# A change to a kernel

A Trainium2 kernel in raw Bass. Each change is traced through the code before it is run; then its result is given, and at the end why.

## The reference

~~~python
import numpy as np
import jax
import jax.numpy as jnp
def _softmax(x, axis=-1):
    return jax.nn.softmax(x, axis=axis)
def _gelu(x):
    return jax.nn.gelu(x, approximate=True)
def _silu(x):
    return jax.nn.silu(x)
def _sigmoid(x):
    return jax.nn.sigmoid(x)
def _layernorm(x, axis=-1, eps=1e-05):
    m = jnp.mean(x, axis=axis, keepdims=True)
    v = jnp.var(x, axis=axis, keepdims=True)
    return (x - m) / jnp.sqrt(v + eps)
def _scatter_add(tgt, idx, src, axis=0):
    return tgt.at[idx].add(src)
def _segment_sum(src, seg, n):
    return jax.ops.segment_sum(src, seg, n)
kernel_name = 'mk_rec_standalone_d1_rec_r8_76b491'
def setup_inputs(seed: int=0):
    np.random.seed(seed)
    _w = jnp.asarray
    def _rec_inputs():
        import jax
        import jax.numpy as jnp
        _rk = jax.random.key(seed)
        r_x = -9.80646e-05 + 1.00041 * jax.random.normal(jax.random.fold_in(_rk, 1), (512, 256), jnp.float32)
        return r_x
    r_x = _rec_inputs()
    def _L0_rec_setup():
        import jax, jax.numpy as jnp
        import numpy as np
        N_FEATURES = 256
        K_DIM = 16
        BATCH = 256
        key = jax.random.key(seed)
        k1, k2, k3 = jax.random.split(key, 3)
        x = jax.random.normal(k1, (BATCH, N_FEATURES), dtype=jnp.float32)
        w = jax.random.normal(k2, (N_FEATURES,), dtype=jnp.float32)
        v = jax.random.normal(k3, (N_FEATURES, K_DIM), dtype=jnp.float32)
        return {'x': x, 'w': w, 'v': v}
    _L0_rec_all = _L0_rec_setup()
    _L0_rec_in = {k: v for k, v in _L0_rec_all.items() if k in ('w', 'v')}
    del _L0_rec_all
    return {'r_x': r_x, 'L0_rec_w': _L0_rec_in['w'], 'L0_rec_v': _L0_rec_in['v']}
def reference(r_x, L0_rec_w, L0_rec_v):
    import jax
    import jax.numpy as jnp
    def _L0_rec_ref(x, w, v):
        import jax, jax.numpy as jnp
        import numpy as np
        N_FEATURES = 256
        K_DIM = 16
        BATCH = 256
        linear = w * x
        vv = v @ v.T
        inter = jnp.einsum('bi,bj,ij->bij', x, x, vv)
        B = x.shape[0]
        return jnp.concatenate([linear, inter.reshape(B, -1)], axis=1)
    y = _L0_rec_ref(r_x, L0_rec_w, L0_rec_v)
    return y
_drawn_inputs = setup_inputs
def setup_inputs(seed=0):
    import zlib
    import numpy as np
    out = dict(_drawn_inputs(seed))
    spreads = {}
    factors = {'L0_rec_w': 3.971}
    for name, (base, spread) in spreads.items():
        noise = np.random.default_rng([zlib.crc32(name.encode()), seed]).standard_normal(out[name].shape)
        drawn = base * np.exp(spread * noise) if base else spread * noise
        out[name] = jnp.asarray(drawn.astype(out[name].dtype))
    for name, factor in factors.items():
        out[name] = (out[name] * factor).astype(out[name].dtype)
    return out
~~~

## The kernel

This version passes the check below.

~~~python
import concourse.bass as bass
from concourse import mybir
from contextlib import ExitStack
def pairwise_interactions(nc: bass.Bass, x: bass.AP, w: bass.AP, v: bass.AP, out: bass.AP):
    fp32 = mybir.dt.float32
    ALU = mybir.AluOpType
    ACT = mybir.ActivationFunctionType
    P = 128
    B, F = x.shape
    K = v.shape[1]
    H = F // P
    CHUNK = 32
    CHUNKS = B // CHUNK
    ROWS = B // P
    BANKS = 8
    DMA = 16
    SLOTS = 4
    PAD = 32
    FOUR = P // PAD
    HEADS = 8
    HEAD_STEPS = FOUR + 1
    HEAD_EACH = FOUR // 2
    PER_HEAD = CHUNK // FOUR
    HEAD_BATCHES = HEADS * FOUR
    PAIRS = FOUR // 2
    HALVED = 1
    TURN_AT = 3
    SCALES_AT = (5, 6)
    LINEAR_AT = 7
    TILE = 64
    TILES = P // TILE
    BLOCK = TILE // K
    SET = BLOCK * TILES
    SETS = 2
    GROUP = SETS * SET
    GROUPS = (B - HEAD_BATCHES) // GROUP
    RUN = 8
    RUNS = F // RUN
    STORES = SETS * TILES
    ROUND = 4
    FULL = GROUPS // ROUND * ROUND
    WIDE = SETS * F
    UNITS = RUN // 2
    PAIR = 2
    MID = 4
    PLACES = UNITS * TILES + 1
    MADE = HEADS * FOUR
    MOVED = HALVED + HEADS * HEAD_EACH
    WARMING = 5
    linear_out = out[:, 0:F]
    inter_out = out[:, F:F + F * F]
    ctx = ExitStack()
    with ctx:
        def sb(name, shape, dt=fp32):
            return ctx.enter_context(nc.sbuf_tensor(name, shape, dt))
        def sem(name):
            return ctx.enter_context(nc.semaphore(name))
        x_head = sb("x_head", [CHUNK, F])
        x_sets = sb("x_sets", [CHUNK, (B - HEAD_BATCHES) // CHUNK, F])
        x_rows = sb("x_rows", [P, ROWS, F])
        x_steps = sb("x_steps", [P, RUN, RUNS, ROWS])
        w_rows = sb("w_rows", [P, F])
        linear = sb("linear", [P, ROWS, F])
        ident = sb("ident", [P, P])
        v_sb = sb("v_sb", [P, H, K])
        head_pick = sb("head_pick", [CHUNK, PER_HEAD, P])
        head_v = sb("head_v", [P, H, FOUR, PAD])
        head_vT = sb("head_vT", [P, F])
        zeros = sb("zeros", [P, P])
        x_pair = sb("x_pair", [P, PAIRS, F])
        pair_sides = sb("pair_sides", [P, PAIRS, F])
        sides = [sb(f"sides{n}", [P, F]) for n in range(2)]
        pick = sb("pick", [CHUNK, ROUND, P])
        block_mask = sb("block_mask", [P, BLOCK])
        v_wide = sb("v_wide", [P, H, SET, K])
        vT = sb("vT", [P, F])
        fixed = sb("fixed", [P, RUN, RUNS, BLOCK])
        scales = sb("scales", [P, RUN, B // BLOCK])
        moving = [sb(f"moving{n}", [P, SETS, F]) for n in range(2)]
        inter = sb("inter", [P, SLOTS, SETS, TILES, RUN * F])
        banks = ctx.enter_context(nc.psum_tensor("banks", [P, BANKS, H, F], fp32))
        bank = [banks[:, n, :, :] for n in range(BANKS)]
        FIRST_SPREAD, FIRST_HALVES, FIRST_WHOLE, HEAD_TURNED = bank[0], bank[1:5], bank[5:7], bank[7]
        FIRST_STEPS = BANKS - 1
        def head_bank(n, pos):
            return bank[(FIRST_STEPS + HEAD_STEPS * (n - 1) + pos) % BANKS]
        def turned_bank(n):
            return head_bank(n + 1, 2)
        def head_out(n):
            at = n % STORES
            return inter[:, n // STORES, at // TILES, at % TILES, :].rearrange("p (e f) -> p e f", e=FOUR)
        def act_count(n, o):
            return o + 1 if n == 0 and o < 2 else HALVED + n * HEAD_EACH + o // 2 + 1
        def dve_count(n, o):
            return o + 1 if n == 0 and o < 2 else HALVED + n * HEAD_EACH + o // 2 + 1
        def load_pair(engine, k, j):
            rows = (H if k == 0 else 1) * PAD
            engine.dma_start(x_pair[j * rows:(j + 1) * rows, k, :],
                             x[2 * k + j:2 * k + j + 1, :].to_broadcast([rows, F])).then_inc(x_pair_loaded[k], DMA)
        def pair_at(i, place):
            n = (1 + PLACES * i + place) % (BANKS // PAIR)
            return banks[:, PAIR * n:PAIR * (n + 1), :, :]
        def place_of(u, h):
            return TILES * u + h + (1 if u >= UNITS // 2 else 0)
        def act_units(m, u):
            return MOVED + m * UNITS + u + 1
        def dve_units(m, u):
            return MOVED + m * UNITS + u + 1
        def four(m, s, h):
            c, g = chunk_of(m, s)
            return (HEAD_BATCHES + c * CHUNK + g * SET) // BLOCK + h
        def chunk_of(m, s):
            return (m // ROUND * SETS + s, m % ROUND) if m < FULL else (FULL // ROUND * SETS, (m - FULL) * SETS + s)
        def slot_of(m):
            return (HEADS // STORES + m) % SLOTS
        def slot_uses(m):
            return (HEADS // STORES + m) // SLOTS
        idle_zeroed = sem("idle_zeroed")
        v_zeroed = sem("v_zeroed")
        v_repeated = sem("v_repeated")
        v_loaded = sem("v_loaded")
        w_loaded = sem("w_loaded")
        x_pair_loaded = [sem(f"x_pair_loaded{n}") for n in range(PAIRS)]
        x_first_loaded = sem("x_first_loaded")
        x_sets_loaded = sem("x_sets_loaded")
        x_rows_loaded = sem("x_rows_loaded")
        ident_zeroed = sem("ident_zeroed")
        ident_ready = sem("ident_ready")
        head_pick_zeroed = sem("head_pick_zeroed")
        picks_zeroed = sem("picks_zeroed")
        head_pick_ready = sem("head_pick_ready")
        pick_ready = sem("pick_ready")
        mask_step = sem("mask_step")
        mask_ready = sem("mask_ready")
        head_turned = sem("head_turned")
        head_vT_ready = sem("head_vT_ready")
        v_wide_ready = sem("v_wide_ready")
        turned = sem("turned")
        vT_ready = sem("vT_ready")
        fixed_ready = sem("fixed_ready")
        x_steps_ready = sem("x_steps_ready")
        scales_turned = sem("scales_turned")
        scales_ready = sem("scales_ready")
        head_spread = sem("head_spread")
        pair_sides_ready = sem("pair_sides_ready")
        head_sides_ready = sem("head_sides_ready")
        spread = sem("spread")
        sides_ready = sem("sides_ready")
        made = sem("made")
        act_moved = sem("act_moved")
        dve_moved = sem("dve_moved")
        stored = [sem(f"stored{j}") for j in range(SLOTS)]
        early_stored = sem("early_stored")
        linear_made = sem("linear_made")
        linear_stored = sem("linear_stored")
        block = ctx.enter_context(nc.Block())
        @block.sync
        def _(sp):
            sp.dma_start(v_sb[:, :, :], v.rearrange("(h p) k -> p h k", p=P)).then_inc(v_loaded, DMA)
            load_pair(sp, 0, 1)
            load_pair(sp, 1, 1)
            sp.dma_start(x_rows[:, :, :], x.rearrange("(p c) f -> p c f", c=ROWS)).then_inc(x_rows_loaded, DMA)
            sp.dma_start(x_sets[:, :, :],
                         x[HEAD_BATCHES:B, :].rearrange("(n p) f -> p n f", p=CHUNK)).then_inc(x_sets_loaded, DMA)
            def store_head(n, e0, e1, done):
                rows = inter_out[n * FOUR + e0:n * FOUR + e1, :]
                sp.dma_start(rows.rearrange("b (p f) -> p b f", p=P), head_out(n)[:, e0:e1, :]).then_inc(done, DMA)
            for j in range(2):
                sp.wait_ge(act_moved, act_count(0, j))
                sp.wait_ge(dve_moved, dve_count(0, j))
                store_head(0, j, j + 1, early_stored)
            sp.wait_ge(act_moved, act_count(0, 2))
            store_head(0, 2, 3, early_stored)
            sp.wait_ge(dve_moved, dve_count(0, 3))
            store_head(0, 3, 4, stored[0])
            sp.wait_ge(act_moved, act_count(1, 0))
            sp.wait_ge(dve_moved, dve_count(1, 1))
            store_head(1, 0, 2, early_stored)
            sp.wait_ge(act_moved, act_count(1, 2))
            sp.wait_ge(dve_moved, dve_count(1, 3))
            store_head(1, 2, 4, stored[0])
            for n in range(2, HEADS):
                sp.wait_ge(act_moved, act_count(n, 2))
                sp.wait_ge(dve_moved, dve_count(n, 3))
                store_head(n, 0, FOUR, stored[n // STORES])
                if n == LINEAR_AT:
                    sp.wait_ge(linear_made, 1)
                    sp.dma_start(linear_out.rearrange("(p c) f -> p c f", c=ROWS), linear[:, :, :]).then_inc(linear_stored, DMA)
            for m in range(GROUPS):
                for h in range(TILES):
                    if h == 0:
                        sp.wait_ge(dve_moved, dve_units(m, UNITS - 1))
                    else:
                        sp.wait_ge(act_moved, act_units(m, UNITS - 1))
                    for s in range(SETS):
                        b = four(m, s, h) * BLOCK
                        sp.dma_start(inter_out[b:b + BLOCK, :].rearrange("b (q f) -> q b f", q=RUNS),
                                     inter[:, slot_of(m), s, h, :]).then_inc(stored[slot_of(m)], DMA)
            sp.wait_ge(linear_stored, DMA)
            sp.wait_ge(early_stored, 4 * DMA)
            for i in range(SLOTS):
                sp.wait_ge(stored[i], STORES * DMA * (slot_uses(GROUPS - 1) + 1))
        @block.gpsimd
        def _(pool):
            pool.memset(ident[:, :], 0.0).then_inc(ident_zeroed, 1)
            pool.wait_ge(ident_zeroed, 1)
            pool.affine_select(out=ident[:, :], in_=ident[:, :], compare_op=ALU.not_equal, fill=1.0,
                               base=0, pattern=[[-1, P]], channel_multiplier=1).then_inc(ident_ready, 1)
            pool.memset(head_pick[:, 1, :], 0.0).then_inc(ident_zeroed, 1)
            pool.wait_ge(ident_zeroed, 2)
            for g0, g1 in ((1, 2), (2, PER_HEAD)):
                if g0 == 2:
                    pool.wait_ge(head_pick_zeroed, 1)
                    pool.wait_ge(v_repeated, 1)
                columns = head_pick[:, g0:g1, :].rearrange("p g (e k) -> p (g e) k", k=PAD)
                pool.affine_select(out=columns, in_=columns, compare_op=ALU.not_equal, fill=1.0, base=-FOUR * g0,
                                   pattern=[[-1, (g1 - g0) * FOUR], [0, PAD]],
                                   channel_multiplier=1).then_inc(head_pick_ready, 1)
            pool.memset(pick[:, :, :], 0.0).then_inc(picks_zeroed, 1)
            pool.memset(block_mask[:, :], 1.0).then_inc(picks_zeroed, 1)
            pool.wait_ge(v_loaded, DMA)
            pool.tensor_copy(v_wide[:, :, :, :], v_sb[:, :, :].rearrange("p h (a k) -> p h a k", a=1)
                             .to_broadcast([P, H, SET, K])).then_inc(v_wide_ready, 1)
            pool.wait_ge(picks_zeroed, 1)
            columns = pick[:, :, :].rearrange("p g (e k) -> p (g e) k", k=K)
            pool.affine_select(out=columns, in_=columns, compare_op=ALU.not_equal, fill=1.0,
                               base=0, pattern=[[-1, CHUNK], [0, K]],
                               channel_multiplier=1).then_inc(pick_ready, 1)
            pool.wait_ge(picks_zeroed, 2)
            for h in range(TILES):
                rows = block_mask[h * TILE:(h + 1) * TILE, :]
                pool.affine_select(out=rows, in_=rows, compare_op=ALU.is_ge, fill=0.0, base=0,
                                   pattern=[[-K, BLOCK]], channel_multiplier=1).then_inc(mask_step, 1)
                pool.wait_ge(mask_step, h + 1)
                pool.affine_select(out=rows, in_=rows, compare_op=ALU.is_ge, fill=0.0, base=K - 1,
                                   pattern=[[K, BLOCK]], channel_multiplier=-1).then_inc(mask_ready, 1)
            pool.wait_ge(mask_ready, TILES)
            pool.wait_ge(x_rows_loaded, DMA)
            pool.tensor_copy(x_steps[:, :, :, :], x_rows[:, :, :].rearrange("p c (q t) -> p t q c", t=RUN)).then_inc(x_steps_ready, 1)
            pool.wait_ge(vT_ready, 1)
            pool.tensor_tensor(fixed[:, :, :, :],
                               vT[:, :].rearrange("p (q t a) -> p t q a", t=RUN, a=1).to_broadcast([P, RUN, RUNS, BLOCK]),
                               block_mask[:, :].rearrange("p (a b c) -> p a b c", a=1, b=1)
                               .to_broadcast([P, RUN, RUNS, BLOCK]),
                               ALU.mult).then_inc(fixed_ready, 1)
            pool.wait_ge(w_loaded, DMA)
            pool.tensor_tensor(linear[:, :, :], x_rows[:, :, :],
                               w_rows[:, :].rearrange("p (a f) -> p a f", a=1).to_broadcast([P, ROWS, F]),
                               ALU.mult).then_inc(linear_made, 1)
        @block.tensor
        def _(pe):
            def spread_head(n, to):
                pe.matmul(to, head_pick[:, n, :], x_head[:, :],
                          start=True, stop=True).then_inc(head_spread, 1)
            def make_first_pair():
                pe.wait_ge(pair_sides_ready, 1)
                for e in range(FOUR):
                    rows, t = slice(e * PAD, (e + 1) * PAD), e % H
                    mm = pe.matmul(FIRST_HALVES[e][:, 0, :], pair_sides[rows, 0, t::H], pair_sides[rows, 0, :],
                                   start=True, stop=True)
                    if t == H - 1:
                        mm.then_inc(made, 1)
            def make_second_pair():
                pe.wait_ge(pair_sides_ready, 2)
                for t in range(H):
                    for e in range(2):
                        rows = slice(e * PAD, (e + 1) * PAD)
                        mm = pe.matmul(FIRST_WHOLE[e][:, t, :], pair_sides[rows, 1, t::H], pair_sides[rows, 1, :],
                                       start=True, stop=True)
                        if t == H - 1:
                            mm.then_inc(made, 1)
            def head_group(n):
                if n == 1:
                    pe.wait_ge(head_vT_ready, 1)
                else:
                    pe.wait_ge(dve_moved, dve_count(n - 2, 1))
                if n < HEADS - 1:
                    if n == 1:
                        pe.wait_ge(head_pick_ready, 2)
                    spread_head(n + 1, head_bank(n, 0)[:, 0, :])
                else:
                    pe.wait_ge(pick_ready, 1)
                    pe.wait_ge(x_sets_loaded, DMA)
                    pe.matmul(head_bank(n, 0).rearrange("p s f -> p (s f)"), pick[:, 0, :],
                              x_sets[:, 0:SETS, :].rearrange("p s f -> p (s f)"), start=True, stop=True).then_inc(spread, 1)
                pe.wait_ge(head_sides_ready, n)
                for t in range(H):
                    for e in range(FOUR):
                        if t == 0:
                            if e == 0 and n >= 2:
                                pe.wait_ge(act_moved, act_count(n - 2, 2))
                            if e == 1 and n >= 2:
                                pe.wait_ge(dve_moved, dve_count(n - 2, 3))
                            if e == 1 and n == TURN_AT + 1:
                                pe.wait_ge(vT_ready, 1)
                            if e == 1 and n - 1 in SCALES_AT:
                                pe.wait_ge(scales_ready, SCALES_AT.index(n - 1) + 1)
                            if e == 1 and n == 1:
                                pe.wait_ge(act_moved, act_count(0, 0))
                            if e == 2 and n == 1:
                                pe.wait_ge(dve_moved, dve_count(0, 0))
                            if e == 3 and n == 1:
                                pe.wait_ge(act_moved, act_count(0, 1))
                            if e == 3 and n >= 2:
                                pe.wait_ge(act_moved, act_count(n - 1, 0))
                        rows = slice(e * PAD, (e + 1) * PAD)
                        mm = pe.matmul(head_bank(n, 1 + e)[:, t, :], sides[n % 2][rows, t::H], sides[n % 2][rows, :],
                                       start=True, stop=True)
                        if t == H - 1:
                            mm.then_inc(made, 1)
            def spread_next(m):
                to = pair_at(m % ROUND, MID)[:, 0, :, :]
                c, g = chunk_of(m + 1, 0)
                if m + 1 < FULL:
                    mm = pe.matmul(to.rearrange("p s f -> p (s f)"), pick[:, g, :],
                                   x_sets[:, c:c + SETS, :].rearrange("p s f -> p (s f)"), start=True, stop=True)
                else:
                    for s in range(SETS):
                        mm = pe.matmul(to[:, s, :], pick[:, g + s, :], x_sets[:, c, :], start=True, stop=True)
                mm.then_inc(spread, 1)
            def make_step(i, u, n, h):
                rows = slice(h * TILE, (h + 1) * TILE)
                mm = pe.matmul(pair_at(i, place_of(u, h))[:, n, :, :].rearrange("p s f -> p (s f)"),
                               fixed[rows, PAIR * u + n, :, :].rearrange("p q c -> p (q c)"),
                               moving[i % 2][rows, :, :].rearrange("p s f -> p (s f)"), start=True, stop=True)
                if n == PAIR - 1:
                    mm.then_inc(made, 1)
            def make_group(m):
                i = m % ROUND
                pe.wait_ge(dve_moved, dve_units(m - 1, 2))
                make_step(i, 0, 0, 0)
                pe.wait_ge(act_moved, act_units(m - 1, 2))
                make_step(i, 0, 0, 1)
                make_step(i, 0, 1, 0)
                make_step(i, 0, 1, 1)
                pe.wait_ge(dve_moved, dve_units(m - 1, 3))
                make_step(i, 1, 0, 0)
                pe.wait_ge(act_moved, act_units(m - 1, 3))
                make_step(i, 1, 0, 1)
                make_step(i, 1, 1, 0)
                make_step(i, 1, 1, 1)
                pe.wait_ge(dve_moved, dve_units(m, 0))
                if m < GROUPS - 1:
                    spread_next(m)
                pe.wait_ge(act_moved, act_units(m, 0))
                make_step(i, 2, 0, 0)
                pe.wait_ge(dve_moved, dve_units(m, 1))
                make_step(i, 2, 0, 1)
                make_step(i, 2, 1, 0)
                make_step(i, 2, 1, 1)
                pe.wait_ge(act_moved, act_units(m, 1))
                make_step(i, 3, 0, 0)
                if m < GROUPS - 1:
                    pe.wait_ge(sides_ready, m + 2)
                make_step(i, 3, 0, 1)
                make_step(i, 3, 1, 0)
                make_step(i, 3, 1, 1)
            pe.wait_ge(idle_zeroed, 1)
            for n in range(WARMING):
                pe.matmul(FIRST_WHOLE[1][:, 0, 0:P], zeros[:, :], zeros[:, :], start=True, stop=True)
            pe.wait_ge(ident_ready, 1)
            pe.wait_ge(v_repeated, 1)
            for h in range(H):
                tr = pe.transpose(HEAD_TURNED[:, 0, h * P:(h + 1) * P],
                                  head_v[:, h, :, :].rearrange("p e k -> p (e k)"), ident[:, :])
            tr.then_inc(head_turned, 1)
            pe.wait_ge(head_pick_ready, 1)
            pe.wait_ge(x_first_loaded, DMA)
            spread_head(1, FIRST_SPREAD[:, 0, :])
            make_first_pair()
            make_second_pair()
            for n in range(1, HEADS):
                head_group(n)
                if n == TURN_AT:
                    pe.wait_ge(v_wide_ready, 1)
                    pe.wait_ge(dve_moved, dve_count(n - 1, 3))
                    for h in range(H):
                        tr = pe.transpose(turned_bank(n)[:, 0, h * P:(h + 1) * P],
                                          v_wide[:, h, :, :].rearrange("p e k -> p (e k)"), ident[:, :])
                    tr.then_inc(turned, 1)
                if n in SCALES_AT:
                    pe.wait_ge(x_steps_ready, 1)
                    pe.wait_ge(dve_moved, dve_count(n - 1, 3))
                    for k in range(RUN // 2):
                        t = SCALES_AT.index(n) * (RUN // 2) + k
                        tr = pe.transpose(turned_bank(n).rearrange("p h (a b) -> p (h a) b", b=P)[:, k, :],
                                          x_steps[:, t, :, :].rearrange("p q c -> p (q c)"), ident[:, :])
                    tr.then_inc(scales_turned, 1)
            pe.wait_ge(act_moved, act_count(HEADS - 2, 2))
            pe.wait_ge(dve_moved, dve_count(HEADS - 2, 3))
            pe.wait_ge(sides_ready, 1)
            pe.wait_ge(fixed_ready, 1)
            for m in range(GROUPS):
                make_group(m)
        @block.scalar
        def _(act):
            load_pair(act, 0, 0)
            load_pair(act, 1, 0)
            act.dma_start(x_head[:, :], x[0:CHUNK, :]).then_inc(x_first_loaded, DMA)
            act.dma_start(w_rows[:, :], w.rearrange("(a f) -> a f", a=1).to_broadcast([P, F])).then_inc(w_loaded, DMA)
            for j in range(2):
                act.wait_ge(made, j + 1)
                act.activation(head_out(0)[:, j, 0:F], FIRST_HALVES[2 * j][:, 0, :], ACT.Copy).then_inc(act_moved, 1)
            act.wait_ge(made, 3)
            act.activation(head_out(0)[:, 2, :], FIRST_WHOLE[0][:, :, :].rearrange("p t f -> p (t f)"),
                           ACT.Copy).then_inc(act_moved, 1)
            for n in range(1, HEADS):
                for e in (0, 2):
                    act.wait_ge(made, n * FOUR + (e + 1))
                    act.activation(head_out(n)[:, e, :], head_bank(n, 1 + e)[:, :, :].rearrange("p t f -> p (t f)"),
                                   ACT.Copy).then_inc(act_moved, 1)
                if n == TURN_AT:
                    act.wait_ge(turned, 1)
                    act.activation(vT[:, :], turned_bank(n)[:, 0, :], ACT.Copy).then_inc(vT_ready, 1)
                if n in SCALES_AT:
                    k = SCALES_AT.index(n)
                    act.wait_ge(scales_turned, k + 1)
                    act.activation(scales[:, k * (RUN // 2):(k + 1) * (RUN // 2), :].rearrange("p t g -> p (t g)"),
                                   turned_bank(n).rearrange("p h f -> p (h f)"), ACT.Copy).then_inc(scales_ready, 1)
            act.wait_ge(scales_ready, len(SCALES_AT))
            for m in range(GROUPS):
                if m == SLOTS - HEADS // STORES:
                    act.wait_ge(early_stored, 4 * DMA)
                if slot_uses(m) > 0:
                    act.wait_ge(stored[slot_of(m)], slot_uses(m) * (STORES * DMA))
                for u in range(UNITS):
                    act.wait_ge(made, MADE + (m * UNITS + u) * TILES + 2)
                    for n in range(PAIR):
                        t = PAIR * u + n
                        for s in range(SETS):
                            move = act.activation(inter[:, slot_of(m), s, 1, t * F:(t + 1) * F],
                                                  pair_at(m % ROUND, place_of(u, 1))[:, n, s, :], ACT.Copy,
                                                  scale=scales[:, t, four(m, s, 1):four(m, s, 1) + 1])
                    move.then_inc(act_moved, 1)
        @block.vector
        def _(dve):
            dve.memset(zeros[:, :], 0.0).then_inc(idle_zeroed, 1)
            dve.memset(head_v[:, :, :, :], 0.0).then_inc(v_zeroed, 1)
            dve.memset(head_pick[:, 2:PER_HEAD, :], 0.0).then_inc(head_pick_zeroed, 1)
            dve.wait_ge(v_zeroed, 1)
            dve.wait_ge(v_loaded, DMA)
            dve.tensor_copy(head_v[:, :, :, 0:K], v_sb[:, :, :].rearrange("p h (a k) -> p h a k", a=1)
                            .to_broadcast([P, H, FOUR, K])).then_inc(v_repeated, 1)
            dve.wait_ge(head_turned, 1)
            for k in range(PAIRS):
                dve.wait_ge(x_pair_loaded[k], 2 * DMA)
                rows = slice(0, P if k == 0 else 2 * PAD)
                dve.tensor_tensor(pair_sides[rows, k, :], HEAD_TURNED[rows, 0, :], x_pair[rows, k, :],
                                  ALU.mult).then_inc(pair_sides_ready, 1)
            dve.tensor_copy(head_vT[:, :], HEAD_TURNED[:, 0, :]).then_inc(head_vT_ready, 1)
            def make_sides(spread_x, n):
                dve.tensor_tensor(moving[n][:, :, :], spread_x,
                                  vT[:, :].rearrange("p (a f) -> p a f", a=1).to_broadcast([P, SETS, F]),
                                  ALU.mult).then_inc(sides_ready, 1)
            dve.wait_ge(head_vT_ready, 1)
            dve.wait_ge(head_spread, 1)
            dve.tensor_tensor(sides[1][:, :], FIRST_SPREAD[:, 0, :], head_vT[:, :], ALU.mult).then_inc(head_sides_ready, 1)
            for j in range(2):
                dve.wait_ge(made, j + 1)
                dve.tensor_copy(head_out(0)[:, j, F:2 * F], FIRST_HALVES[2 * j + 1][:, 0, :]).then_inc(dve_moved, 1)
            dve.wait_ge(made, 4)
            dve.tensor_copy(head_out(0)[:, 3, :], FIRST_WHOLE[1][:, :, :].rearrange("p t f -> p (t f)")).then_inc(dve_moved, 1)
            for n in range(1, HEADS):
                if n >= 2:
                    dve.wait_ge(made, n * FOUR)
                if n < HEADS - 1:
                    dve.wait_ge(head_spread, n + 1)
                    dve.tensor_tensor(sides[(n + 1) % 2][:, :], head_bank(n, 0)[:, 0, :], head_vT[:, :],
                                      ALU.mult).then_inc(head_sides_ready, 1)
                else:
                    dve.wait_ge(vT_ready, 1)
                    dve.wait_ge(spread, 1)
                    make_sides(head_bank(n, 0), 0)
                for e in (1, 3):
                    dve.wait_ge(made, n * FOUR + (e + 1))
                    dve.tensor_copy(head_out(n)[:, e, :],
                                    head_bank(n, 1 + e)[:, :, :].rearrange("p t f -> p (t f)")).then_inc(dve_moved, 1)
            dve.wait_ge(scales_ready, len(SCALES_AT))
            for m in range(GROUPS):
                if m == SLOTS - HEADS // STORES:
                    dve.wait_ge(early_stored, 4 * DMA)
                if slot_uses(m) > 0:
                    dve.wait_ge(stored[slot_of(m)], slot_uses(m) * (STORES * DMA))
                for u in range(UNITS):
                    if u == UNITS // 2 and m < GROUPS - 1:
                        dve.wait_ge(spread, m + 2)
                        make_sides(pair_at(m % ROUND, MID)[:, 0, :, :], (m + 1) % 2)
                    dve.wait_ge(made, MADE + (m * UNITS + u) * TILES + 1)
                    t, g, step = PAIR * u, four(m, 0, 0), four(m, 1, 0) - four(m, 0, 0)
                    dve.tensor_tensor(inter[:, slot_of(m), :, 0, t * F:(t + PAIR) * F]
                                      .rearrange("p s (t f) -> p t s f", t=PAIR),
                                      pair_at(m % ROUND, place_of(u, 0)),
                                      scales[:, t:t + PAIR, g:g + step + 1:step]
                                      .rearrange("p t (s a) -> p t s a", a=1).to_broadcast([P, PAIR, SETS, F]),
                                      ALU.mult).then_inc(dve_moved, 1)
_INS = ['r_x', 'L0_rec_w', 'L0_rec_v']
def kernel(**inputs):
    import numpy as _np
    import concourse.bacc as _bacc
    from concourse import mybir as _mybir
    from concourse.bass_utils import run_bass_kernel_spmd as _run
    nc = _bacc.Bacc("TRN2", target_bir_lowering=False, num_devices=1)
    arrays, args = {}, []
    for name in _INS:
        a = _np.ascontiguousarray(inputs[name])
        arrays[f"in_{name}_dram"] = a
        args.append(nc.dram_tensor(f"in_{name}_dram", a.shape, _mybir.dt.from_np(a.dtype), kind="ExternalInput").ap())
    b, f = inputs['r_x'].shape
    args.append(nc.dram_tensor("out_0_dram", (b, f + f * f), _mybir.dt.float32, kind="ExternalOutput").ap())
    pairwise_interactions(nc, *args)
    r = _run(nc, [arrays], core_ids=[0])
    return r.results[0]["out_0_dram"]
~~~

## The check

Each version is built for the chip and then run in the instruction-level simulator with its race detector on. The run must end, and the outputs must be finite and agree with the reference within bounds. A version can fail by a data race, a semaphore race, a deadlock, NaN or inf, wrong values, a read of memory that it has not written, or a refusal by the build. The simulator fills memory that was never written with NaN and refuses most reads of bytes that still belong to an earlier tile.

## Change 1, to the kernel above

~~~diff
--- before.py
+++ after.py
@@ -46,7 +46,8 @@
     PLACES = UNITS * TILES + 1
     MADE = HEADS * FOUR
     MOVED = HALVED + HEADS * HEAD_EACH
-    WARMING = 5
+    WARMING = (4, 2)
+    MORE_WARMING = {1: 3, 2: 3}
     linear_out = out[:, 0:F]
     inter_out = out[:, F:F + F * F]
     ctx = ExitStack()
@@ -55,7 +56,7 @@
             return ctx.enter_context(nc.sbuf_tensor(name, shape, dt))
         def sem(name):
             return ctx.enter_context(nc.semaphore(name))
-        x_head = sb("x_head", [CHUNK, F])
+        x_head = sb("x_head", [P, F])
         x_sets = sb("x_sets", [CHUNK, (B - HEAD_BATCHES) // CHUNK, F])
         x_rows = sb("x_rows", [P, ROWS, F])
         x_steps = sb("x_steps", [P, RUN, RUNS, ROWS])
@@ -63,7 +64,7 @@
         linear = sb("linear", [P, ROWS, F])
         ident = sb("ident", [P, P])
         v_sb = sb("v_sb", [P, H, K])
-        head_pick = sb("head_pick", [CHUNK, PER_HEAD, P])
+        head_pick = sb("head_pick", [P, PER_HEAD, P])
         head_v = sb("head_v", [P, H, FOUR, PAD])
         head_vT = sb("head_vT", [P, F])
         zeros = sb("zeros", [P, P])
@@ -127,6 +128,7 @@
         ident_zeroed = sem("ident_zeroed")
         ident_ready = sem("ident_ready")
         head_pick_zeroed = sem("head_pick_zeroed")
+        x_head_zeroed = sem("x_head_zeroed")
         picks_zeroed = sem("picks_zeroed")
         head_pick_ready = sem("head_pick_ready")
         pick_ready = sem("pick_ready")
@@ -210,6 +212,10 @@
             pool.wait_ge(ident_zeroed, 2)
             for g0, g1 in ((1, 2), (2, PER_HEAD)):
                 if g0 == 2:
+                    pool.wait_ge(head_pick_ready, 1)
+                    pool.memset(x_head[CHUNK:2 * CHUNK, :], 0.0).then_inc(x_head_zeroed, 1)
+                    pool.memset(x_head[2 * CHUNK:P, :], 0.0).then_inc(x_head_zeroed, 1)
+                    pool.wait_ge(x_head_zeroed, 2)
                     pool.wait_ge(head_pick_zeroed, 1)
                     pool.wait_ge(v_repeated, 1)
                 columns = head_pick[:, g0:g1, :].rearrange("p g (e k) -> p (g e) k", k=PAD)
@@ -327,15 +333,27 @@
                     mm.then_inc(made, 1)
             def make_group(m):
                 i = m % ROUND
-                pe.wait_ge(dve_moved, dve_units(m - 1, 2))
+                if m > 0:
+                    pe.wait_ge(dve_moved, dve_units(m - 1, 2))
+                else:
+                    pe.wait_ge(act_moved, act_count(HEADS - 2, 2))
+                    pe.wait_ge(dve_moved, dve_count(HEADS - 2, 3))
+                    pe.wait_ge(fixed_ready, 1)
+                    pe.wait_ge(sides_ready, 1)
                 make_step(i, 0, 0, 0)
-                pe.wait_ge(act_moved, act_units(m - 1, 2))
+                if m > 0:
+                    pe.wait_ge(act_moved, act_units(m - 1, 2))
                 make_step(i, 0, 0, 1)
                 make_step(i, 0, 1, 0)
                 make_step(i, 0, 1, 1)
-                pe.wait_ge(dve_moved, dve_units(m - 1, 3))
+                if m > 0:
+                    pe.wait_ge(dve_moved, dve_units(m - 1, 3))
+                else:
+                    pe.wait_ge(act_moved, act_count(HEADS - 1, 2))
+                    pe.wait_ge(dve_moved, dve_count(HEADS - 1, 3))
                 make_step(i, 1, 0, 0)
-                pe.wait_ge(act_moved, act_units(m - 1, 3))
+                if m > 0:
+                    pe.wait_ge(act_moved, act_units(m - 1, 3))
                 make_step(i, 1, 0, 1)
                 make_step(i, 1, 1, 0)
                 make_step(i, 1, 1, 1)
@@ -355,22 +373,29 @@
                 make_step(i, 3, 0, 1)
                 make_step(i, 3, 1, 0)
                 make_step(i, 3, 1, 1)
+            def work_on_zeros(n, to):
+                for _ in range(n):
+                    pe.matmul(to[:, 0, 0:P], zeros[:, :], zeros[:, :], start=True, stop=True)
             pe.wait_ge(idle_zeroed, 1)
-            for n in range(WARMING):
-                pe.matmul(FIRST_WHOLE[1][:, 0, 0:P], zeros[:, :], zeros[:, :], start=True, stop=True)
+            work_on_zeros(WARMING[0], FIRST_WHOLE[1])
             pe.wait_ge(ident_ready, 1)
             pe.wait_ge(v_repeated, 1)
             for h in range(H):
                 tr = pe.transpose(HEAD_TURNED[:, 0, h * P:(h + 1) * P],
                                   head_v[:, h, :, :].rearrange("p e k -> p (e k)"), ident[:, :])
             tr.then_inc(head_turned, 1)
+            work_on_zeros(WARMING[1], FIRST_WHOLE[1])
             pe.wait_ge(head_pick_ready, 1)
             pe.wait_ge(x_first_loaded, DMA)
+            pe.wait_ge(x_head_zeroed, 2)
             spread_head(1, FIRST_SPREAD[:, 0, :])
             make_first_pair()
             make_second_pair()
             for n in range(1, HEADS):
                 head_group(n)
+                if n in MORE_WARMING:
+                    pe.wait_ge(dve_moved, dve_count(n - 1, 1))
+                    work_on_zeros(MORE_WARMING[n], head_bank(n + 1, 0))
                 if n == TURN_AT:
                     pe.wait_ge(v_wide_ready, 1)
                     pe.wait_ge(dve_moved, dve_count(n - 1, 3))
@@ -386,17 +411,13 @@
                         tr = pe.transpose(turned_bank(n).rearrange("p h (a b) -> p (h a) b", b=P)[:, k, :],
                                           x_steps[:, t, :, :].rearrange("p q c -> p (q c)"), ident[:, :])
                     tr.then_inc(scales_turned, 1)
-            pe.wait_ge(act_moved, act_count(HEADS - 2, 2))
-            pe.wait_ge(dve_moved, dve_count(HEADS - 2, 3))
-            pe.wait_ge(sides_ready, 1)
-            pe.wait_ge(fixed_ready, 1)
             for m in range(GROUPS):
                 make_group(m)
         @block.scalar
         def _(act):
             load_pair(act, 0, 0)
             load_pair(act, 1, 0)
-            act.dma_start(x_head[:, :], x[0:CHUNK, :]).then_inc(x_first_loaded, DMA)
+            act.dma_start(x_head[0:CHUNK, :], x[0:CHUNK, :]).then_inc(x_first_loaded, DMA)
             act.dma_start(w_rows[:, :], w.rearrange("(a f) -> a f", a=1).to_broadcast([P, F])).then_inc(w_loaded, DMA)
             for j in range(2):
                 act.wait_ge(made, j + 1)
~~~

### Trace

1. The diff, in order.
   - `WARMING` becomes `(4, 2)`; `MORE_WARMING = {1: 3, 2: 3}` is new.
   - `x_head` goes from `[CHUNK, F]` to `[P, F]`, and `head_pick` from `[CHUNK, PER_HEAD, P]` to `[P, PER_HEAD, P]`.
   - Semaphore `x_head_zeroed` is new.
   - Pool gets a wait on `head_pick_ready`, two memsets of `x_head` rows 32:64 and 64:128, and a wait for 2.
   - `make_group` has different PSUM waits for m = 0.
   - `work_on_zeros` writes bank 6 (4 then 2 matmuls), and `head_bank(n + 1, 0)` after head groups 1 and 2.
   - PE waits `x_head_zeroed` 2 before the first spread.
   - Four waits before the group loop go away.
   - The `x_head` DMA names rows 0:CHUNK.

2. Space and shapes. A tensor of 32 partitions already reserves its bytes on all 128, so neither widening costs space. `spread_head` multiplies `head_pick[:, n, :]` (128 × 128) by `x_head[:, :]` (128 × 256), giving 128 × 256 fp32, 1 KiB of one bank. Contractions match at 128.

3. Who writes `head_pick` rows 32:128? `pool.memset(head_pick[:, 1, :], 0.0)` covers all 128 partitions of slice 1, and `dve.memset(head_pick[:, 2:PER_HEAD, :], 0.0)` covers slices 2 to 7. Slice 0 is unwritten, but `spread_head` is called with n = 1 and then `n + 1` for n = 1..6, so only 1..7 are read. The select fills 1.0 where p − 4·g0 − i = 0. For g0 = 1, i = 0..3 gives p = 4..7. For g0 = 2, i = 0..23 gives p = 8..31. No partition from 32 up reaches zero, so those rows keep 0. The selected rows are what the 32-row version had.

4. Do those zeros land before the select and the read? Pool waits `ident_zeroed` 2 before slice 1 is selected, and `head_pick_zeroed` 1 before the others. PE waits `head_pick_ready` 1 before spread 1 and 2 before spread 2. Both remain in force.

5. Could `x_head` rows 32:128 be NaN, making 0 · NaN in the spread? Pool writes 32:64 and 64:128, and the DMA writes 0:32: the union is 128 rows with no overlap, so DMA and memsets need no mutual order. PE waits `x_first_loaded` 16 and `x_head_zeroed` 2. The semaphore has exactly two increments, both from Pool, so 2 means both memsets completed. Later spreads follow these waits on the same PE queue. The contraction adds 96 products of zero.

6. Can the new Pool waits hang? `head_pick_ready` reaches 1 from the g0 = 1 select, issued just before. `x_head_zeroed` reaches 2 from Pool's own memsets. Neither depends on PE. `v_repeated` needs only `v_loaded` and `v_zeroed`. PE's first spread therefore waits on nothing that waits for PE. The memsets are SBUF-only, legal for Pool, at starts 32 and 64.

7. Early warming. `FIRST_WHOLE[1]` is bank 6. The additional two matmuls sit after the transposes into bank 7 and before `make_second_pair`, the first real writer of bank 6. DVE reads bank 6 only after `made` 4. `zeros` is covered by `idle_zeroed`. `make_second_pair` uses `start=True` and covers columns 0:512 of bank 6, so no warming zeros survive. Between them come full-array spread 1 and a wait for `pair_sides`. The Skill's PSUM page reports the collision for different row tiles of one tiling mode writing one bank; the warming takes 128 rows and `make_second_pair` 32, which is not one mode, and `made` 1..4 come after the warming.

8. Warming after group 1. `head_bank(2, 0)` is bank (7 + 5) % 8 = 4. Its previous tenant is `FIRST_HALVES[3]`, read by DVE at j = 1, its second `dve_moved` increment. The added wait is `dve_count(0, 1)`, the special case returning 2. That closes the reader. Group 1 itself uses banks 7, 0, 1, 2, 3. DVE reaches 2 after `made` 2, issued by the first pair, so no cycle. Spread 3 then overwrites columns 0:256 in bank 4, and DVE waits `head_spread` 3 before reading.

9. Warming after group 2. `head_bank(3, 0)` is bank 17 % 8 = 1, last holding group 1, e = 1 (`head_bank(1, 2)` = bank 9 % 8 = 1), read by DVE. The wait is `dve_count(1, 1)` = 1 + 2 + 0 + 1 = 4. The DVE sequence is 1, 2, 3 for group 0, then 4 for group 1 e = 1, so 4 is that copy. ACT's older read of bank 1 was passed by `act_count(0, 0)` in group 1. To reach 4, DVE needs `head_spread` 2 and `made` 6, both issued in group 1. No hang.

10. Group 0 of the main loop is the riskiest. Old code waited 15/15, then `dve_units(-1, 2)` = 17 − 4 + 2 + 1 = 16. New code enters at `act_count(6, 2)` = 1 + 12 + 1 + 1 = 15 and `dve_count(6, 3)` = 15. Which banks does unit 0 write? `place_of(0, 0)` = 0 gives pair 1, banks 2 and 3; `place_of(0, 1)` = 1 gives pair 2, banks 4 and 5. Head group 6 starts at bank 32 % 8 = 0: spread 0, e0..e3 in 1, 2, 3, 4. Group 7 starts at 37 % 8 = 5: spread 5, e0..e3 in 6, 7, 0, 1.
    - Bank 2: group 6 e1, DVE, count 14.
    - Bank 3: group 6 e2, ACT, count 15.
    - Bank 4: group 6 e3, DVE, count 15.
    - Bank 5: spread read by `make_sides(head_bank(n, 0), 0)`, whose increment is `sides_ready` 1, waited.
    Nothing of group 7's e banks is touched, so the lower threshold suffices.

11. Unit 1 writes place 2, pair 3 (banks 6, 7), and place 3, pair 0 (banks 0, 1): all four e banks of group 7. The new waits ahead of it are `act_count(7, 2)` = 17 and `dve_count(7, 3)` = 17, the last head moves of each engine. Both precede the first unit-1 matmul, so the skipped `act_units(-1, 3)` = 17 is already satisfied.

12. Turned banks: `turned_bank(6)` is bank 7, read by ACT into `scales`; group 7's e = 1 waits `scales_ready` 2 before writing it. `turned_bank(5)` is bank 2, covered likewise in group 6. `fixed` and `moving[0]` have `fixed_ready` 1 and `sides_ready` 1 before the first step.

13. Liveness and later groups. The 17s depend on `made` up to 32, all issued in group 7. `spread_next(0)` still follows `dve_units(0, 0)` for bank 2. For m ≥ 1 every old wait remains. `made` increments keep their PE order, so thresholds from MADE + 1 are unchanged; warming matmuls increment nothing.

14. Weighing. The riskiest new access is the group-0 unit-0 write into banks 2 to 5 while group 7 is still being moved; `act_count(HEADS - 2, 2)`, `dve_count(HEADS - 2, 3)` and `sides_ready` 1 close it. The zero padding is fully written and the extra matmuls hit drained banks. A pass is the forecast.

Verdict before the run: it passes the check (chance of passing: 93 in 100).

### Result

The version passed the check.

## Why change 1 passed

A near version failed with a data race:

~~~text
RaceCondition: Serialization hazard (Pool instruction with Q7 core 2 writing SBUF partitions 32-47 then Pool instruction with Q7 core 0 writing SBUF partitions 32-47): the earlier instruction is Pool instruction #9 and engine Pool is only synchronized with Pool instructions through #8 when the current instruction issues; two Q7 cores both reading, or both writing, the same 16 SBUF partitions at the same time can corrupt data and hang the Pool engine (seen on trn2 hardware). Make the Pool engine wait for the earlier instruction's completion before it issues the current one.
Earlier instruction:
[cut]
~~~

From that version to this one:

~~~diff
--- before.py
+++ after.py
@@ -213,6 +213,8 @@
             for g0, g1 in ((1, 2), (2, PER_HEAD)):
                 if g0 == 2:
+                    pool.wait_ge(head_pick_ready, 1)
                     pool.memset(x_head[CHUNK:2 * CHUNK, :], 0.0).then_inc(x_head_zeroed, 1)
                     pool.memset(x_head[2 * CHUNK:P, :], 0.0).then_inc(x_head_zeroed, 1)
+                    pool.wait_ge(x_head_zeroed, 2)
                     pool.wait_ge(head_pick_zeroed, 1)
                     pool.wait_ge(v_repeated, 1)
~~~

The most fragile place is Pool's queue around the two new `x_head` memsets. The rule comes from the message: two Q7 cores must not both read, or both write, the same 16 partitions at once. Cores are counted from the operand's start partition.

The g0 = 1 `affine_select` on `head_pick` starts at partition 0, so core 2 writes 32-47. The memset of `x_head[CHUNK:2 * CHUNK, :]` starts at 32, so core 0 writes 32-47. The tensors differ, yet the partitions are shared. The near version had no wait between them, and its message names exactly this pairing. Pool instruction #9 is likely that select. `pool.wait_ge(head_pick_ready, 1)` now holds the memset until the select has completed.

The same reasoning covers the other side. The memset of `x_head[2 * CHUNK:P, :]` has core 0 writing 64-79, which core 4 would write in the g0 = 2 select. `pool.wait_ge(x_head_zeroed, 2)` orders them; dropping that wait alone is not run. The two memsets write 32-63 and 64-127, sharing no partitions.

The data side also holds: PE waits for `x_first_loaded` and `x_head_zeroed` 2, so all 128 rows are written before the first spread. In group 0 of the main loop, counts 15/15 and `sides_ready` 1 release banks 2 to 5, and 17/17 release the other four.

The trace in hindsight. The forecast was right. Steps 10 and 11 decided it: recounted, banks 2, 3 and 4 are released by counts 14, 15 and 15, bank 5 by `sides_ready` 1, and banks 6, 7, 0 and 1 by 17/17.

The gap is in step 6. It tested the new Pool waits only for a hang and called the memsets "legal for Pool, at starts 32 and 64", without asking which Q7 cores write those partitions. That is the hazard the two new waits close, so the reasons for the pass are incomplete.

The result settles, in the simulator, that the changed group-0 waits and the warming matmuls raise no race there; it settles nothing about the chip.

To carry over. When Pool compute instructions with different start partitions are put next to each other, map each Q7 core from its operand's start partition and check for a completion wait wherever two cores would write, or read, the same 16 partitions, even in unrelated tensors.
